# A change to a kernel

A Trainium2 kernel in raw Bass. Each change is traced through the code before it is run; then its result is given, and at the end why.

## The inputs

From the reference program:

~~~python
kernel_name = 'mk_prb_d1_jaxref_r2_45f734'
_drawn_inputs = setup_inputs
def setup_inputs(seed: int=0):
    np.random.seed(seed)
    _w = jnp.asarray
    def _L0_attn_setup():
        import jax, jax.numpy as jnp
        import numpy as np
        NUM_HEADS = 16
        WINDOW = 64
        def _rel_pos_bias(rel_bias, window):
            coords = jnp.arange(window)
            rel = coords[:, None] - coords[None, :] + (window - 1)
            bias = rel_bias[rel]
            return jnp.transpose(bias, (2, 0, 1))
        key = jax.random.key(seed)
        ks = jax.random.split(key, 5)
        B, S, D = (8, 2048, 512)
        x = jax.random.normal(ks[0], (B, S, D), dtype=jnp.float32)
        qkv_w = jax.random.normal(ks[1], (D, 3 * D), dtype=jnp.float32) * (1.0 / np.sqrt(D))
        qkv_b = jnp.zeros((3 * D,), dtype=jnp.float32)
        proj_w = jax.random.normal(ks[2], (D, D), dtype=jnp.float32) * (1.0 / np.sqrt(D))
        proj_b = jnp.zeros((D,), dtype=jnp.float32)
        rel_bias = jax.random.normal(ks[3], (2 * WINDOW - 1, NUM_HEADS), dtype=jnp.float32) * 0.02
        return {'x': x, 'qkv_w': qkv_w, 'qkv_b': qkv_b, 'proj_w': proj_w, 'proj_b': proj_b, 'rel_bias': rel_bias}
    _L0_attn_in = _L0_attn_setup()
    def _L0_ffn_setup():
        import jax, jax.numpy as jnp
        import numpy as np
        B, T, C, H, E = (4, 1024, 512, 1024, 8)
        CAPACITY_FACTOR = 1.0
        key = jax.random.key(seed)
        ks = jax.random.split(key, 5)
        scale = 0.02
        return {'x': jax.random.normal(ks[0], (B, T, C), dtype=jnp.float32), 'Wg': jax.random.normal(ks[1], (E, C), dtype=jnp.float32) * scale, 'W1': jax.random.normal(ks[2], (E, H, C), dtype=jnp.float32) * scale, 'W2': jax.random.normal(ks[3], (E, C, H), dtype=jnp.float32) * scale, 'W3': jax.random.normal(ks[4], (E, H, C), dtype=jnp.float32) * scale}
    _L0_ffn_in = _L0_ffn_setup()
    _d = {'L0_attn_x': _L0_attn_in['x'], 'L0_attn_qkv_w': _L0_attn_in['qkv_w'], 'L0_attn_qkv_b': _L0_attn_in['qkv_b'], 'L0_attn_proj_w': _L0_attn_in['proj_w'], 'L0_attn_proj_b': _L0_attn_in['proj_b'], 'L0_attn_rel_bias': _L0_attn_in['rel_bias'], 'L0_ffn_Wg': _L0_ffn_in['Wg'], 'L0_ffn_W1': _L0_ffn_in['W1'], 'L0_ffn_W2': _L0_ffn_in['W2'], 'L0_ffn_W3': _L0_ffn_in['W3']}
    _x0 = _d['L0_attn_x']
    _d['L0_attn_x'] = jax.random.normal(jax.random.fold_in(jax.random.key(seed), 1), (2, 4096, 512), dtype=_x0.dtype)
    del _x0
    return _d
def setup_inputs(seed=0):
    import zlib
    import numpy as np
    out = dict(_drawn_inputs(seed))
    spreads = {'L0_attn_qkv_b': (0.0, 0.1), 'L0_attn_proj_b': (0.0, 0.1)}
    factors = {'L0_attn_rel_bias': 27.386,
     'L0_ffn_Wg': 8.0,
     'L0_ffn_W1': 8.0,
     'L0_ffn_W2': 8.0,
     'L0_ffn_W3': 8.0}
    for name, (base, spread) in spreads.items():
        noise = np.random.default_rng([zlib.crc32(name.encode()), seed]).standard_normal(out[name].shape)
        drawn = base * np.exp(spread * noise) if base else spread * noise
        out[name] = jnp.asarray(drawn.astype(out[name].dtype))
    for name, factor in factors.items():
        out[name] = (out[name] * factor).astype(out[name].dtype)
    return out
~~~

## The kernel

This version passes the check below. Parts that the changes do not touch are left out, as marked.

~~~python
from contextlib import ExitStack
import concourse.bass as bass
from concourse import mybir
from concourse.alu_op_type import AluOpType as ALU
ACT = mybir.ActivationFunctionType
AX = mybir.AxisListType
F32 = mybir.dt.float32
F32R = mybir.dt.float32r
BF16 = mybir.dt.bfloat16
I32 = mybir.dt.int32
U32 = mybir.dt.uint32
P = 128
N = 8192
C = 512
KC = C // P
T = 512
NCH = N // T
TT = T // P
# ... lines 19 to 21 left out
G = 4
# ... lines 23 to 37 left out
class Lists:
    def __init__(self, nc, ctx):
        def sb(name, shape, dt=F32):
            return ctx.enter_context(nc.sbuf_tensor(name, shape, dt))
        def sem(name):
            return ctx.enter_context(nc.semaphore(name))
# ... lines 44 to 52 left out
        self.x_in, self.x_res, self.xn = (sb(n, [P, TT, C]) for n in ("x_in", "x_res", "xn"))
        self.hot_b = self.xn[:, 0:2, :].bitcast(BF16).rearrange("p a (t b) -> p a t b", b=P)
        self.raw = [self.xn[:, 2:4, :].rearrange("p a b -> p (a b)"), sb("raw", [P, 1024])[:, :]]
        self.list_step = sem("list_step")
        self.values_ready, self.hot_ready, self.hot_mm, self.got_ready, self.idx_ready = (sem(n) for n in (
            "values_ready", "hot_ready", "hot_mm", "got_ready", "idx_ready"))
        self.w_in = [sem(f"w_in_{i}") for i in range(2)]
        self.xg_in, self.out_stored = sem("xg_in"), sem("out_stored")
# ... lines 61 to 95 left out
def expert_list(nc, dve, k, e, par, scattered=None):
# ... lines 97 to 100 left out
    v.scalar_tensor_tensor(k.idx_f[:, :], k.got[:, 1, :], float(P), k.got[:, 0, :], ALU.mult, ALU.add).then_inc(k.list_step, 1)
    v.tensor_tensor(k.got[:, 2, :], k.got[:, 2, :], k.got[:, 3, :], ALU.add).then_inc(k.list_step, 1)
    dve.wait_ge(k.list_step, STEPS * e + 3)
    v.tensor_copy(k.idx[par][:, :], k.idx_f[:, :]).then_inc(k.idx_ready, 1)
    v.tensor_tensor(k.weight[par][:, :], k.got[:, 2, :], k.got[:, 4, :], ALU.add).then_inc(k.list_step, 1)
# ... lines 106 to 111 left out
def attention_block(nc, d, lists):
    ctx = ExitStack()
    with ctx:
        def sb(name, shape, dt=F32):
            return ctx.enter_context(nc.sbuf_tensor(name, shape, dt))
        def sem(name):
            return ctx.enter_context(nc.semaphore(name))
        wqk_hi, wqk_lo = sb("wqk_hi", [P, 2 * G, KC, P], F32R), sb("wqk_lo", [P, 2 * G, KC, P], F32R)
# ... lines 120 to 123 left out
        qk_bias, v_bias, p_bias = sb("qk_bias", [P, 2 * G]), sb("v_bias", [P, C]), sb("p_bias", [P, C])
        ident, x_in, x_res, xn = lists.ident, lists.x_in, lists.x_res, lists.xn
# ... lines 126 to 129 left out
        k_diag = sb("k_diag", [P, T // W, G, W])
# ... lines 131 to 136 left out
        ot_hi, ot_lo = sb("ot_hi", [P, G, T], F32R), sb("ot_lo", [P, G, T], F32R)
        g_sb = sb("g_sb", [P, T])
# ... lines 139 to 149 left out
        RAW = [x_res[:, 0:2, :].rearrange("p a b -> p (a b)"), x_res[:, 2:4, :].rearrange("p a b -> p (a b)"),
               pn_sb[:, :, :, :].rearrange("p t h k -> p (t h k)")]
        ps = ctx.enter_context(nc.psum_tensor("ps", [P, 8, 512], F32))
        QB, KB, SP, OT = 0, 1, 2, 4
        V_BANK, P_BANK, X_BANK, G_BANK = (5, 6, 7, 5), (6, 7, 5, 6), (7, 5, 6, QB), 5
        LAST_BANK = (6, 7, 6, 7)
        SEARCH, TOTAL, POS_T, WGT_T = 5, 6, KB, QB
        s_bank = ps[:, SP:SP + 2, :].rearrange("p b (t h k) -> p (b t) h k", t=2, h=4)
        x_first_in, wg_in = sem("x_first_in"), sem("wg_in")
# ... lines 159 to 161 left out
        const_in = sem("const_in")
        raw_in = [sem(f"raw_in_{i}") for i in range(3)]
        raw_hi, raw_lo = sem("raw_hi"), sem("raw_lo")
        consts = sem("consts")
        x_loaded, xn_ready, xn_stored = sem("x_loaded"), sem("xn_ready"), sem("xn_stored")
        stat_ready, mv_ready, veps_ready, rstd_ready = sem("stat_ready"), sem("mv_ready"), sem("veps_ready"), sem("rstd_ready")
        xt_mm, xt_hi_ready, xt_ready = sem("xt_mm"), sem("xt_hi_ready"), sem("xt_ready")
        gate_mm, gate_sb_ready, gate_stored, scores_in = sem("gate_mm"), sem("gate_sb_ready"), sem("gate_stored"), sem("scores_in")
        top_rows, top_t_mm, top_row_ready, top_mm, top_ready = (sem(n) for n in (
            "top_rows", "top_t_mm", "top_row_ready", "top_mm", "top_ready"))
        exps_ready, select_step, part_counts, count_mm, gt_eq_ready, room_mm = (sem(n) for n in (
            "exps_ready", "select_step", "part_counts", "count_mm", "gt_eq_ready", "room_mm"))
        chosen_ready, base_mm, total_part, total_mm, pos_ready, wgt_ready, pos_t_mm, wgt_t_mm = (sem(n) for n in (
            "chosen_ready", "base_mm", "total_part", "total_mm", "pos_ready", "wgt_ready", "pos_t_mm", "wgt_t_mm"))
        wgt_copied, wgt_part_ready, wgt_rest_ready = sem("wgt_copied"), sem("wgt_part_ready"), sem("wgt_rest_ready")
        q_mm, k_mm, q_ready = sem("q_mm"), sem("k_mm"), sem("q_ready")
        ka_ready, kb_ready = sem("ka_ready"), sem("kb_ready")
        v_mm, v_ready = sem("v_mm"), sem("v_ready")
        s_mm, s_ready, max_ready, sub_ready = sem("s_mm"), sem("s_ready"), sem("max_ready"), sem("sub_ready")
        exp_ready, sum_ready, rec_ready, norm_ready = sem("exp_ready"), sem("sum_ready"), sem("rec_ready"), sem("norm_ready")
        pt_mm, pta_ready, ptb_ready = sem("pt_mm"), sem("pta_ready"), sem("ptb_ready")
# ... lines 183 to 188 stand in the diff
                ((wp_hi, wp_lo), "p a b -> p (a b)")))
            order = [(wqk, d["wqk"], 0), (wqk, d["wqk"], 1), (wv, d["wv"], 0), (wv, d["wv"], 1),
                     (wqk, d["wqk"], 2), (wqk, d["wqk"], 3), (wp, d["wp"], 0), (wp, d["wp"], 1)]
            for (hi, lo), src, u in order:
                c0 = slice(1024 * u, 1024 * (u + 1))
                yield src[:, c0], hi[:, c0], lo[:, c0]
        units = list(raw_units())
        Q0_SPLIT, V_SPLIT, ALL_SPLIT = 1, 4, len(units)
        block = ctx.enter_context(nc.Block())
        @block.sync
        def _(sp):
            sp.dma_start(x_in[:, 0:2, :], d["x"][0, :, 0:2, :]).then_inc(x_first_in, 16)
            sp.dma_start(x_in[:, 2:4, :], d["x"][0, :, 2:4, :]).then_inc(x_loaded, 16)
# ... lines 202 to 214 left out
            def keep_scores(c):
                sp.wait_ge(gate_sb_ready, c + 1)
                for j in range(4):
                    sp.dma_start(d["gate"][j, bass.ds(E * c, E), :], g_sb[32 * j:32 * j + E, :]).then_inc(gate_stored, 16)
            def load_x(c):
                sp.dma_start(x_in[:, :, :], d["x"][c]).then_inc(x_loaded, 16)
            def store_out(c):
                sp.wait_ge(out_ready, TT * (c + 1))
                sp.dma_start(d["out"][c], x_res[:, :, :]).then_inc(out_stored, 16)
                if not isinstance(c, int) or c < NCH - 1:
                    sp.wait_ge(out_stored, 16 * (c + 1))
            def load_res(c):
                sp.dma_start(x_res[:, :, :], d["x"][c]).then_inc(res_loaded, 16)
# ... lines 228 to 234 left out
            with sp.Fori(1, NCH - 2) as c:
# ... lines 236 to 240 left out
            keep_scores(NCH - 2)
            keep_xn(NCH - 1)
            terms, old = (gate_s, above, ties, upto), E * (NCH - 1)
            sp.wait_ge(gate_stored, 64 * (NCH - 1))
            for j, term in enumerate(terms):
                sp.dma_start(term[0:old, :], d["gate"][j, 0:old, :]).then_inc(scores_in, 16)
            store_out(NCH - 3)
            load_res(NCH - 2)
            sp.wait_ge(gate_sb_ready, NCH)
            for j, term in enumerate(terms):
                sp.dma_start(term[old:P, :], g_sb[32 * j:32 * j + E, :]).then_inc(scores_in, 16)
            store_out(NCH - 2)
            load_res(NCH - 1)
            sp.wait_ge(xn_stored, 16 * NCH)
            sp.wait_ge(xt_mm, KC * NCH)
            for u in range(2):
                sp.dma_start(lists.raw[u], d["w13"][0, u]).then_inc(lists.w_in[u], 16)
            store_out(NCH - 1)
        @block.gpsimd
        def _(pool):
# ... lines 261 to 268 left out
                nc.gpsimd.memset(pattern[:, j:j + 1], j + 1).then_inc(consts, 1)
            wide = dict(allow_small_or_imprecise_dtypes=True)
            nc.gpsimd.iota(lists.iota_b[:, :], [[1, P]], 0, 0, **wide).then_inc(consts, 1)
            nc.gpsimd.iota(lists.iota_a[:, :], [[1, NS]], 0, 0, **wide).then_inc(consts, 1)
            nc.gpsimd.iota(lists.iota_t[:, :], [[1, NT]], 0, 0, **wide).then_inc(consts, 1)
            nc.gpsimd.iota(lists.iota_p[:, :], [[0, 1]], 0, 1, **wide).then_inc(consts, 1)
            pool.wait_ge(consts, 10)
            nc.gpsimd.affine_select(out=ident[:, :], in_=ident[:, :], compare_op=ALU.not_equal, fill=1.0,
                                    base=0, pattern=[[-1, P]], channel_multiplier=1).then_inc(consts, 1)
            def layernorm_rstd(c):
                pool.wait_ge(veps_ready, c + 1)
                nc.gpsimd.tensor_tensor(rstd[:, :], veps[:, :], power[:, :], ALU.pow).then_inc(rstd_ready, 1)
            def residual(c):
# ... lines 282 to 324 stand in the diff
                act.wait_ge(raw_in[u % 3], 16 * (u // 3 + 1))
                nc.scalar.activation(units[u][1], RAW[u % 3], ACT.Copy).then_inc(raw_hi, 1)
            def xt_hi_part(c):
                for k in range(KC):
                    act.wait_ge(xt_mm, KC * c + k + 1)
                    nc.scalar.activation(xt_hi[:, k, :], ps[:, X_BANK[k], :], ACT.Copy).then_inc(xt_hi_ready, 1)
            def step(s, g, c, scores, qk, pv, next_x, both=False):
                if qk:
                    act.wait_ge(q_mm, s + 1)
                    if scores:
                        act.wait_ge(s_mm, 2 * s)
                    nc.scalar.activation(q_sb[:, :], ps[:, QB, :], ACT.Identity, bias=qk_bias[:, g:g + 1]).then_inc(q_ready, 1)
                if pv:
                    act.wait_ge(pt_mm, 2 * (s - 2) + 2)
                    if not isinstance(s, int) or s >= 3:
                        act.wait_ge(o_mm, s - 2)
                    for out, src in diagonal_blocks(0):
                        i = nc.scalar.activation(out, src, ACT.Copy)
                    i.then_inc(pta_ready, 1)
                    if both:
                        for out, src in diagonal_blocks(1):
                            i = nc.scalar.activation(out, src, ACT.Copy)
                        i.then_inc(ptb_ready, 1)
                if scores:
                    act.wait_ge(sub_ready, s)
# ... lines 350 to 356 stand in the diff
                        if h == 1:
                            i.then_inc(ka_ready, 1)
                        if h == 3:
                            i.then_inc(kb_ready, 1)
                if next_x:
                    xt_hi_part(c + 1)
                if pv:
                    act.wait_ge(o_mm, s - 1)
                    m = (g + 2) % G
                    if m == 0 and not (isinstance(s, int) and s < 6):
                        act.wait_ge(p_mm, TT * (c if g == 2 else c + 1))
                    nc.scalar.activation(ot_hi[:, m, :], ps[:, OT, :], ACT.Copy).then_inc(o_hi_ready, 1)
            def chunk(c, first=False):
                for g in range(G):
                    s = G * c + g
                    step(s, g, c, scores=not (first and g == 0), qk=True, pv=not (first and g < 2), next_x=(g == 3))
            split_hi(0)
            split_hi(1)
            xt_hi_part(0)
            for u in range(2, ALL_SPLIT):
                split_hi(u)
            act.wait_ge(const_in, 96)
            act.wait_ge(consts, 15)
# ... lines 380 to 386 stand in the diff
                    nc.scalar.activation(exps[:, :], gate_s[:, :], ACT.Exp, bias=top[:, 0:1]).then_inc(exps_ready, 1)
            step(G * NCH, 0, NCH, scores=True, qk=False, pv=True, next_x=False, both=True)
            step(G * NCH + 1, 1, NCH, scores=False, qk=False, pv=True, next_x=False, both=True)
            act.wait_ge(wgt_t_mm, 1)
            for e in range(E):
                i = nc.scalar.activation(lists.wgt[:, e, :].rearrange("p (c j) -> p c j", j=TT),
                                         ps[:, WGT_T, :].rearrange("p (j c e) -> p e c j", j=TT, e=E)[:, e], ACT.Copy)
            i.then_inc(wgt_copied, 1)
            act.wait_ge(wgt_copied, 1)
            for j in range(3):
# ... lines 397 to 402 stand in the diff
                pe.wait_ge(xn_ready, TT * (c + 1))
                for k in range(KC):
                    if isinstance(c, int) and c == 1 and k == 0:
                        pe.wait_ge(v_ready, TT)
                    if k < 3 and (not isinstance(c, int) or c >= 2):
                        pe.wait_ge(out_ready, TT * (c - 2) + k + 2)
                    if k == 3 and (not isinstance(c, int) or c >= 1):
                        pe.wait_ge(q_ready, G * c)
                    for t in range(TT):
                        i = nc.tensor.transpose(ps[:, X_BANK[k], P * t:P * (t + 1)], xn[:, t, P * k:P * (k + 1)], ident[:, :])
                    i.then_inc(xt_mm, 1)
            def gate(c):
                pe.wait_ge(xt_ready, KC * (c + 1))
# ... lines 416 to 451 left out
            def project_v(c, t, last=False):
                bank = (LAST_BANK if last else V_BANK)[t]
# ... lines 454 to 463 left out
            def probs_t(s):
                pe.wait_ge(norm_ready, s + 1)
                if isinstance(s, int) and s == G * NCH - 1:
# ... lines 467 to 476 left out
            def pv(s, m):
                pe.wait_ge(pta_ready, s + 1)
                pe.wait_ge(ptb_ready, s + 1)
                if not isinstance(s, int) or s >= 1:
                    pe.wait_ge(o_ready, s)
                for t in range(TT):
                    for h in range(4):
                        col = HD * (4 * m + h)
                        i = nc.tensor.matmul(ps[HD * h:HD * (h + 1), OT, P * t:P * (t + 1)],
                                             v_sb[:, t, col:col + HD], pt_diag[:, t, h, :], start=True, stop=True)
                i.then_inc(o_mm, 1)
            def project_out(c, t, last=False):
                bank = (LAST_BANK if last else P_BANK)[t]
# ... lines 490 to 500 stand in the diff
                    i = split3(nc, ps[:, bank, :], ot_hi[:, k, P * t:P * (t + 1)], ot_lo[:, k, P * t:P * (t + 1)],
                               wp_hi[:, k, :], wp_lo[:, k, :], k == 0, k == KC - 1)
                i.then_inc(p_mm, 1)
            def chunk(c, first=False):
                s = G * c
                if not first:
                    scores(s - 1)
                if first:
                    pe.wait_ge(wg_in, 16)
                    gate(c)
                    pe.wait_ge(raw_lo, Q0_SPLIT)
                pe.wait_ge(xt_ready, KC * (c + 1))
                project_q(s, 0)
                if not first:
                    probs_t(s - 2)
                project_k(s, 0)
                if not first:
# ... lines 518 to 525 left out
                if not first:
# ... lines 527 to 529 left out
                if not first:
# ... lines 531 to 537 left out
                if not first:
# ... lines 539 to 545 left out
                if not first:
# ... lines 547 to 550 left out
                project_k(s + 3, 3)
                xt(c + 1)
                pv(s + 1, 1)
            def row_matmul(out, lhs, rhs):
                return nc.tensor.matmul(out, lhs, rhs, start=True, stop=True)
            def count(i):
                pe.wait_ge(part_counts, i + 1)
                row_matmul(ps[:, SEARCH, 0:3], same[:, :], cnt[:, :]).then_inc(count_mm, 1)
            def last_chunk():
                c, s = NCH - 1, G * (NCH - 1)
                scores(s - 1)
                gate(c)
                project_q(s, 0)
                probs_t(s - 2)
# ... lines 565 to 574 stand in the diff
                count(1)
                pe.wait_ge(top_row_ready, 1)
                row_matmul(ps[:, SEARCH, P:P + 1], top_row[0:1, :], one[0:1, 0:1]).then_inc(top_mm, 1)
                for t in range(TT):
                    project_v(c, t, last=True)
                    count(2 + t)
                scores(s + 1)
                count(6)
                for t in range(TT):
                    project_out(c - 1, t, last=True)
                    count(7 + t)
                project_q(s + 2, 2)
                count(11)
                probs_t(s)
                project_k(s + 2, 2)
                count(12)
# ... lines 591 to 593 left out
                count(13)
                project_q(s + 3, 3)
                count(14)
                probs_t(s + 1)
                project_k(s + 3, 3)
                count(15)
                pv(s + 1, 1)
                scores(s + 3)
                pe.wait_ge(gt_eq_ready, 2)
                row_matmul(ps[:, SEARCH, 0:1], same[:, :], cnt[:, 0:1]).then_inc(room_mm, 1)
                row_matmul(ps[:, SEARCH, 1:2], earlier[:, :], cnt[:, 1:2]).then_inc(room_mm, 1)
                probs_t(s + 2)
                pv(s + 2, 2)
                pe.wait_ge(chosen_ready, 1)
                row_matmul(ps[:, SEARCH, 2:3], earlier[:, :], cnt[:, 2:3]).then_inc(base_mm, 1)
                pe.wait_ge(ka_ready, G * NCH)
                pe.wait_ge(kb_ready, G * NCH)
                pe.wait_ge(pos_ready, 1)
                for t in range(TT):
                    i = nc.tensor.transpose(ps[:, POS_T, P * t:P * (t + 1)], pos[:, P * t:P * (t + 1)], ident[:, :])
# ... lines 614 to 620 stand in the diff
                for t in range(TT):
                    i = nc.tensor.transpose(ps[:, WGT_T, P * t:P * (t + 1)], exps[:, P * t:P * (t + 1)], ident[:, :])
                i.then_inc(wgt_t_mm, 1)
                for t in range(TT):
                    project_out(c, t, last=True)
                    if t == 1:
                        for g in range(GROUPS):
                            compact(nc, pe, lists, ps[:, SEARCH, :], 0, g)
            pe.wait_ge(consts, 15)
            xt(0)
            chunk(0, first=True)
            with pe.Fori(1, NCH - 1) as c:
                chunk(c)
            last_chunk()
        @block.vector
        def _(dve):
# ... lines 637 to 640 left out
            def layernorm_stats(c):
# ... lines 642 to 656 left out
                nc.vector.tensor_scalar(veps[:, :], mv[:, :, 1], EPS, None, ALU.add).then_inc(veps_ready, 1)
# ... lines 658 to 670 left out
            def gate_rows(c):
# ... lines 672 to 674 left out
                nc.vector.tensor_copy(g_sb[:, :], ps[:, G_BANK, :]).then_inc(gate_sb_ready, 1)
            def scale_and_bias(s, m):
                for b in range(2):
                    dve.wait_ge(s_mm, 2 * s + b + 1)
                    if b == 0 and (not isinstance(s, int) or s >= 1):
                        dve.wait_ge(exp_ready, s)
                    nc.vector.scalar_tensor_tensor(
                        s_sb[:, 2 * b:2 * b + 2, :, :].rearrange("p t h k -> p t (h k)"),
                        ps[:, SP + b, :].rearrange("p (t n) -> p t n", t=2), SCALE,
                        rel[:, 4 * m:4 * m + 4, :].rearrange("p h k -> p (h k)").unsqueeze(1).to_broadcast([P, 2, 4 * W]),
                        ALU.mult, ALU.add).then_inc(s_ready, 1)
                dve.wait_ge(s_ready, 2 * s + 2)
                nc.vector.tensor_reduce(s_max[:, :], s_sb[:, :, :, :].rearrange("p t h k -> p (t h) k"), AX.X, ALU.max).then_inc(max_ready, 1)
            def normaliser(s):
                dve.wait_ge(exp_ready, s + 1)
                nc.vector.tensor_reduce(s_sum[:, :], p_sb[:, :, :, :].rearrange("p t h k -> p (t h) k"), AX.X, ALU.add).then_inc(sum_ready, 1)
                dve.wait_ge(sum_ready, s + 1)
# ... lines 692 to 702 stand in the diff
                if not isinstance(s, int) or s >= 1:
                    dve.wait_ge(o_mm, s)
                for out, src in diagonal_blocks(1):
                    i = nc.vector.tensor_copy(out, src)
                i.then_inc(ptb_ready, 1)
            def k_part(s, g):
                dve.wait_ge(k_mm, s + 1)
                for h in (2, 3):
                    r = slice(HD * h, HD * (h + 1))
                    i = nc.vector.tensor_scalar(k_diag[r, :, h, :], ps[r, KB, :].rearrange("p (w k) -> p w k", k=W),
                                                qk_bias[r, G + g:G + g + 1], None, ALU.add)
                i.then_inc(kb_ready, 1)
            def v_part(c, t, last=False):
                if t == 0 and (not isinstance(c, int) or c >= 1):
                    dve.wait_ge(o_mm, G * c)
                dve.wait_ge(v_mm, TT * c + t + 1)
                nc.vector.tensor_tensor(v_sb[:, t, :], ps[:, (LAST_BANK if last else V_BANK)[t], :], v_bias[:, :],
                                        ALU.add).then_inc(v_ready, 1)
            def o_lo_part(s, m):
                dve.wait_ge(o_hi_ready, s + 1)
                nc.vector.tensor_tensor(ot_lo[:, m, :], ps[:, OT, :], ot_hi[:, m, :].bitcast(F32), ALU.subtract).then_inc(o_ready, 1)
            def chunk(c, first=False):
                s = G * c
                if not first:
                    scale_and_bias(s - 1, 3)
                    probs_t_part(s - 2)
                    normaliser(s - 1)
                k_part(s, 0)
                if first:
                    v_part(c, 0)
                    v_part(c, 1)
                else:
                    o_lo_part(s - 2, 2)
                    gate_rows(c)
                layernorm_stats(c + 1)
                scale_and_bias(s, 0)
                if not first:
                    probs_t_part(s - 1)
                normaliser(s)
                k_part(s + 1, 1)
                layernorm_apply(c + 1)
                if not first:
                    o_lo_part(s - 1, 3)
                for t in range(2 if first else 0, TT):
                    v_part(c, t)
                scale_and_bias(s + 1, 1)
                if not first:
                    for t in range(TT - 1):
                        finish_rows(c - 1, t)
                probs_t_part(s)
                normaliser(s + 1)
                k_part(s + 2, 2)
                o_lo_part(s, 0)
                if not first:
                    finish_rows(c - 1, TT - 1)
                scale_and_bias(s + 2, 2)
                probs_t_part(s + 1)
                normaliser(s + 2)
                k_part(s + 3, 3)
                xt_lo_part(c + 1)
                o_lo_part(s + 1, 1)
# ... lines 764 to 772 left out
            def take_bits(i):
                dve.wait_ge(count_mm, i + 1)
                then(v.tensor_scalar(reach[:, :], ps[:, SEARCH, 0:3], float(CAP), 0.0, ALU.is_ge, ALU.add, accum_out=kept[:, :]))
                then(v.tensor_copy(kept_i[:, :], kept[:, :]))
                then(v.scalar_tensor_tensor(key[:, :], kept_i[:, :], 30 - 2 * i, key[:, :], ALU.logical_shift_left, ALU.bitwise_or))
            def search(i):
                if i > 0:
                    take_bits(i - 1)
                then(v.scalar_tensor_tensor(cand[:, :], pattern[:, :], 30 - 2 * i, key[:, 0:1].to_broadcast([P, 3]),
                                            ALU.logical_shift_left, ALU.bitwise_or))
                threshold_float()
                for j in range(3):
                    n = v.tensor_scalar(hits[:, j, :], gate_s[:, :], thr[:, j:j + 1].bitcast(F32), 0.0, ALU.is_ge, ALU.add,
                                        accum_out=cnt[:, j:j + 1])
                n.then_inc(part_counts, 1)
            def last_chunk():
# ... lines 789 to 803 stand in the diff
                v.tensor_copy(top_row[0:1, :].rearrange("p (c e) -> p c e", e=E),
                              top_e[0:1, :].unsqueeze(1).to_broadcast([1, NCH, E])).then_inc(top_row_ready, 1)
                search(1)
                o_lo_part(s - 1, 3)
                dve.wait_ge(top_mm, 1)
                v.tensor_scalar(top[:, :], ps[:, SEARCH, P:P + 1], -1.0, None, ALU.mult).then_inc(top_ready, 1)
                search(2)
                for t in range(TT):
                    v_part(c, t, last=True)
                    search(3 + t)
# ... lines 814 to 820 stand in the diff
                search(13)
                o_lo_part(s, 0)
                search(14)
                scale_and_bias(s + 2, 2)
                search(15)
                normaliser(s + 2)
                take_bits(15)
                then(v.tensor_copy(cand[:, :], key[:, 0:1].to_broadcast([P, 3])))
                threshold_float()
                bound = thr[:, 0:1].bitcast(F32)
                v.tensor_scalar(above[:, :], gate_s[:, :], bound, 0.0, ALU.is_gt, ALU.add, accum_out=cnt[:, 0:1]).then_inc(gt_eq_ready, 1)
                v.tensor_scalar(ties[:, :], gate_s[:, :], bound, 0.0, ALU.is_equal, ALU.add, accum_out=cnt[:, 1:2]).then_inc(gt_eq_ready, 1)
                o_lo_part(s + 1, 1)
                scale_and_bias(s + 3, 3)
                dve.wait_ge(gt_eq_ready, 2)
                then(v.tensor_tensor_scan(upto[:, :], ones_row[:, :], ties[:, :], 0.0, ALU.mult, ALU.add))
                dve.wait_ge(room_mm, 2)
                then(v.tensor_scalar(room[:, 0:1], ps[:, SEARCH, 0:1], -1.0, float(CAP), ALU.mult, ALU.add))
                then(v.tensor_tensor(room[:, 1:2], room[:, 0:1], ps[:, SEARCH, 1:2], ALU.subtract))
                then(v.scalar_tensor_tensor(ties[:, :], upto[:, :], room[:, 1:2], ties[:, :], ALU.is_le, ALU.mult))
                v.scalar_tensor_tensor(above[:, :], above[:, :], 1.0, ties[:, :], ALU.mult, ALU.add,
                                       accum_out=cnt[:, 2:3]).then_inc(chosen_ready, 1)
                normaliser(s + 3)
                dve.wait_ge(chosen_ready, 1)
                then(v.tensor_tensor_scan(upto[:, :], ones_row[:, :], above[:, :], 0.0, ALU.mult, ALU.add))
                dve.wait_ge(base_mm, 1)
                then(v.tensor_scalar(room[:, 0:1], ps[:, SEARCH, 2:3], -1.0 - N, None, ALU.add))
                then(v.scalar_tensor_tensor(upto[:, :], upto[:, :], room[:, 0:1], above[:, :], ALU.add, ALU.mult))
                v.tensor_scalar(pos[:, :], upto[:, :], float(N), None, ALU.add).then_inc(pos_ready, 1)
# ... lines 850 to 852 left out
                o_lo_part(s + 2, 2)
# ... lines 854 to 866 left out
                then(v.reciprocal(room[:, 1:2], room[:, 1:2]))
                v.tensor_scalar(exps[:, :], exps[:, :], room[:, 1:2], None, ALU.mult).then_inc(wgt_ready, 1)
                then(v.tensor_scalar(part_i[:, :], pos_i[:, :], 7, None, ALU.logical_shift_right))
                then(to_experts(lists.slot_a, part_i[:, :]))
                dve.wait_ge(xn_stored, 16 * NCH)
                dve.wait_ge(xt_mm, KC * NCH)
                slots_one_hot(nc, dve, lists, 0, 0)
                o_lo_part(s + 3, 3)
                slots_one_hot(nc, dve, lists, 0, 1)
                places_one_hot(nc, dve, lists, 0)
                dve.wait_ge(wgt_part_ready, 3)
                weights_one_hot(nc, dve, lists, 0)
                for g in range(2, GROUPS):
# ... lines 880 to 893 stand in the diff
            split_lo(1)
            xt_lo_part(0)
            for u in range(2, V_SPLIT):
                split_lo(u)
            gate_rows(0)
            for u in range(V_SPLIT, ALL_SPLIT):
                split_lo(u)
            dve.wait_ge(const_in, 96)
            dve.wait_ge(consts, 15)
            chunk(0, first=True)
            with dve.Fori(1, NCH - 1) as c:
                chunk(c)
            last_chunk()
def expert_block(nc, d, lists):
    ctx = ExitStack()
    with ctx:
        def sb(name, shape, dt=F32):
            return ctx.enter_context(nc.sbuf_tensor(name, shape, dt))
        def sem(name):
            return ctx.enter_context(nc.semaphore(name))
# ... lines 914 to 917 left out
        xg, y, ident = lists.x_in, lists.x_res, lists.ident
# ... lines 919 to 921 left out
        ps = ctx.enter_context(nc.psum_tensor("ps_e", [P, 8, 512], F32))
        DOWN, LISTS = 4, 7
        w_hi_ready, w_ready = sem("w_hi_ready"), sem("w_ready")
        xgt_mm, xgt_hi_ready, xgt_ready = sem("xgt_mm"), sem("xgt_hi_ready"), sem("xgt_ready")
        up1_mm, up3_mm, silu_ready, hm_ready = sem("up1_mm"), sem("up3_mm"), sem("silu_ready"), sem("hm_ready")
        h_hi_ready, h_ready = sem("h_hi_ready"), sem("h_ready")
        down_mm, y_mm, y_ready, scattered = sem("down_mm"), sem("y_mm"), sem("y_ready"), sem("scattered")
# ... lines 929 to 952 left out
        def _(pool):
# ... lines 954 to 957 left out
            def scatter(q, par, tile0):
                for t in range(TT):
# ... lines 960 to 963 left out
                    nc.gpsimd.indirect_dma_start(
                        out=d["out"], out_offset=bass.IndirectOffsetOnAxis(ap=lists.idx[par][:, tile0 + t:tile0 + t + 1], axis=0),
                        in_=y[:, t, :], in_offset=None, compute_op=ALU.add).then_inc(scattered, 16)
            pool.wait_ge(lists.out_stored, 16 * NCH)
            def expert(e, par, first=False, last=False):
                q = HALVES * e
                gather_half(q + 1, par, TT, e + 1)
                if not first:
# ... lines 972 to 975 left out
            expert(0, 0, first=True)
# ... lines 977 to 985 left out
        def _(act):
            def split_hi(e, u):
# ... lines 988 to 994 left out
                nc.scalar.activation(unit_views(u)[0], raw[u % 2], ACT.Copy).then_inc(w_hi_ready, 1)
            def xgt_hi_part(q):
                for k in range(KC):
                    act.wait_ge(xgt_mm, KC * q + k + 1)
                    nc.scalar.activation(xgt_hi[:, k, :], ps[:, k, :], ACT.Copy).then_inc(xgt_hi_ready, 1)
            def half(e, q, hf, par, splits, last=False):
                for m in range(FM):
# ... lines 1002 to 1012 left out
                    nc.scalar.activation(h_hi[:, m, :], hm[:, m % 2, :], ACT.Copy).then_inc(h_hi_ready, 1)
# ... lines 1014 to 1017 left out
                for t in range(TT):
                    act.wait_ge(y_mm, TT * q + t + 1)
                    if t == 0 and isinstance(q, int) and q == 0:
                        act.wait_ge(lists.out_stored, 16 * NCH)
# ... lines 1022 to 1024 left out
                    nc.scalar.activation(y[:, t, :], ps[:, DOWN + t, :], ACT.Copy, scale=weight[par][:, s:s + 1]).then_inc(y_ready, 1)
            def expert(e, par, first=False, last=False):
                q = HALVES * e
                half(e, q, 0, par, first_splits(0) if first else [(e, FM + i) for i in range(FM // 2)])
# ... lines 1029 to 1033 left out
            expert(0, 0, first=True)
# ... lines 1035 to 1099 left out
        def _(dve):
# ... lines 1101 to 1110 left out
            def half(q, splits, lists_of=None, first=False):
# ... lines 1112 to 1115 left out
                for m in range(FM):
                    n = FM * q + m
                    if lists_of is not None:
                        if m == 0 and not first:
                            slots_one_hot(nc, dve, lists, lists_of, 0)
                        if m == 0 and first:
# ... lines 1122 to 1132 left out
            def expert(e, par, first=False, last=False, second_next=True):
                q = HALVES * e
                half(q, first_splits(0) if first else [(e, FM + i) for i in range(FM // 2)], lists_of=None if last else e + 1, first=first)
# ... lines 1136 to 1148 left out
            expert(0, 0, first=True)
# ... lines 1150 to 1155 left out
def build_kernel(nc, x, wqk, wv, wp, wg, rel, qkb, vb, pb, same, earlier, w13, w2, out):
    ctx = ExitStack()
    with ctx:
        lists = Lists(nc, ctx)
        xn = nc.dram_tensor("xn_rows", [N, C], F32, kind="Internal").ap()
# ... lines 1161 to 1167 left out
def kernel(L0_attn_x, L0_attn_qkv_w, L0_attn_qkv_b, L0_attn_proj_w, L0_attn_proj_b, L0_attn_rel_bias,
# ... lines 1169 to 1182 left out
    arrays = {
        "x": x.reshape(N, C),
        "wqk": rows(L0_attn_qkv_w)[:, :, :2 * C].reshape(P, KC, 2, G, P).transpose(0, 3, 2, 1, 4).reshape(P, -1),
# ... lines 1186 to 1189 left out
        "qkb": qkv_b[:2 * C].reshape(2 * G, P).T,
# ... lines 1191 to 1205 left out
~~~

## The check

Each version is built for the chip and then run in the instruction-level simulator with its race detector on. The run must end, and the outputs must be finite and agree with the reference within bounds. A version can fail by a data race, a semaphore race, a deadlock, NaN or inf, wrong values, a read of memory that it has not written, or a refusal by the build. The simulator fills memory that was never written with NaN and refuses most reads of bytes that still belong to an earlier tile.

## Change 1, to the kernel above

~~~diff
--- before.py
+++ after.py
@@ -183,6 +183,7 @@
         o_mm, o_hi_ready, o_ready = sem("o_mm"), sem("o_hi_ready"), sem("o_ready")
         p_mm, out_ready, out_stored = sem("p_mm"), sem("out_ready"), lists.out_stored
         res_loaded, res_ready = sem("res_loaded"), sem("res_ready")
+        rows_copied = sem("rows_copied")
         def raw_units():
             wqk, wv, wp = ([w[...].rearrange(r) for w in ws] for ws, r in (
                 ((wqk_hi, wqk_lo), "p g a b -> p (g a b)"), ((wv_hi, wv_lo), "p a b -> p (a b)"),
@@ -282,43 +283,65 @@
                 pool.wait_ge(res_loaded, 16 * (c + 1))
                 nc.gpsimd.tensor_tensor(x_res[:, :, :], x_res[:, :, :],
                                         p_bias[:, :].unsqueeze(1).to_broadcast([P, TT, C]), ALU.add).then_inc(res_ready, 1)
-            def softmax(s):
+            def finish_rows(c, t):
+                if t == 0:
+                    pool.wait_ge(res_ready, c + 1)
+                pool.wait_ge(rows_copied, TT * (c - NCH + 2) + t + 1)
+                nc.gpsimd.tensor_tensor(x_res[:, t, :], g_sb[:, :], x_res[:, t, :], ALU.add).then_inc(out_ready, 1)
+            def subtract_max(s):
                 pool.wait_ge(max_ready, s + 1)
                 nc.gpsimd.tensor_tensor(s_sb[:, :, :, :], s_sb[:, :, :, :],
                                         s_max[:, :].rearrange("p (t h) -> p t h", t=TT).unsqueeze(3)
                                         .to_broadcast([P, TT, 4, W]), ALU.subtract).then_inc(sub_ready, 1)
+            def normalise(s):
                 pool.wait_ge(rec_ready, s + 1)
                 if not isinstance(s, int) or s >= 1:
                     pool.wait_ge(pt_mm, 2 * s)
                 nc.gpsimd.tensor_tensor(pn_sb[:, :, :, :], p_sb[:, :, :, :],
                                         s_rec[:, :].rearrange("p (t h) -> p t h", t=TT).unsqueeze(3)
                                         .to_broadcast([P, TT, 4, W]), ALU.mult).then_inc(norm_ready, 1)
-            def chunk(c, first=False, last=False):
+            def softmax(s):
+                subtract_max(s)
+                normalise(s)
+            def chunk(c, first=False):
                 if not first:
                     softmax(G * c - 1)
-                if not last:
-                    layernorm_rstd(c + 1)
+                layernorm_rstd(c + 1)
                 softmax(G * c)
                 if not first:
                     pool.wait_ge(const_in, 96)
                     residual(c - 1)
                 softmax(G * c + 1)
                 softmax(G * c + 2)
+            def last_chunk():
+                c, s = NCH - 1, G * (NCH - 1)
+                softmax(s - 1)
+                softmax(s)
+                residual(c - 1)
+                subtract_max(s + 1)
+                for t in range(TT):
+                    finish_rows(c - 1, t)
+                normalise(s + 1)
+                softmax(s + 2)
+                softmax(s + 3)
+                residual(c)
             pool.wait_ge(consts, 15)
             layernorm_rstd(0)
             pool.wait_ge(raw_lo, ALL_SPLIT)
             chunk(0, first=True)
             with pool.Fori(1, NCH - 1) as c:
                 chunk(c)
-            chunk(NCH - 1, last=True)
-            softmax(G * NCH - 1)
-            residual(NCH - 1)
+            last_chunk()
             for j in range(2):
                 pool.wait_ge(wgt_part_ready, j + 1)
                 nc.gpsimd.tensor_tensor(lists.wgt[:, :, :], lists.wgt[:, :, :], lists.wgt_parts[:, :, :, j], ALU.subtract).then_inc(wgt_rest_ready, 1)
+            finish_rows(NCH - 1, 0)
+            finish_rows(NCH - 1, 1)
             pool.wait_ge(xn_ready, TT * NCH)
             pool.wait_ge(lists.idx_ready, 1)
             gather(nc, pool, lists, d["xn_rows"], 0, 0)
+            finish_rows(NCH - 1, 2)
+            finish_rows(NCH - 1, 3)
         @block.scalar
         def _(act):
             def split_hi(u):
@@ -350,7 +373,7 @@
                     nc.scalar.activation(p_sb[:, :, :, :], s_sb[:, :, :, :], ACT.Exp).then_inc(exp_ready, 1)
                 if qk:
                     act.wait_ge(k_mm, s + 1)
-                    for h in range(4 if both else 2):
+                    for h in range(4 if both and g > 0 else 2):
                         r = slice(HD * h, HD * (h + 1))
                         i = nc.scalar.activation(k_diag[r, :, h, :], ps[r, KB, :].rearrange("p (w k) -> p w k", k=W),
                                                  ACT.Identity, bias=qk_bias[r, G + g:G + g + 1])
@@ -380,7 +403,15 @@
             chunk(0, first=True)
             with act.Fori(1, NCH - 1) as c:
                 chunk(c)
+            def copy_rows(c, t):
+                act.wait_ge(p_mm, TT * c + t + 1)
+                act.wait_ge(out_ready, TT * c + t)
+                nc.scalar.activation(g_sb[:, :], ps[:, LAST_BANK[t], :], ACT.Copy).then_inc(rows_copied, 1)
             for g in range(G):
+                if g == 2:
+                    act.wait_ge(scores_in, 128)
+                    for t in range(TT):
+                        copy_rows(NCH - 2, t)
                 step(G * (NCH - 1) + g, g, NCH - 1, scores=True, qk=True, pv=True, next_x=False, both=True)
                 if g == 2:
                     act.wait_ge(top_ready, 1)
@@ -397,6 +428,8 @@
                 if j >= 1:
                     act.wait_ge(wgt_rest_ready, j)
                 nc.scalar.activation(lists.wgt_parts[:, :, :, j], lists.wgt[:, :, :], ACT.Copy).then_inc(wgt_part_ready, 1)
+            for t in range(TT):
+                copy_rows(NCH - 1, t)
         @block.tensor
         def _(pe):
             def xt(c):
@@ -490,11 +523,11 @@
                 if t == 0:
                     pe.wait_ge(o_ready, G * (c + 1))
                     if isinstance(c, int) and c == NCH - 1:
-                        pe.wait_ge(out_ready, TT * c)
+                        pe.wait_ge(rows_copied, TT)
                     else:
                         pe.wait_ge(v_ready, TT * (c + 2))
                 elif last and t >= 2:
-                    pe.wait_ge(out_ready, TT * c + t - 1)
+                    pe.wait_ge(rows_copied, TT * (c - NCH + 2) + t - 1)
                 elif t == 3:
                     pe.wait_ge(out_ready, TT * c + 1)
                 for k in range(KC):
@@ -565,10 +598,10 @@
                 project_k(s, 0)
                 pv(s - 2, 2)
                 scores(s)
+                count(0)
                 project_q(s + 1, 1)
                 probs_t(s - 1)
                 project_k(s + 1, 1)
-                count(0)
                 pe.wait_ge(top_rows, 1)
                 nc.tensor.transpose(ps[0:1, SEARCH, P:2 * P], top[:, 0:1], ident[:, :]).then_inc(top_t_mm, 1)
                 pv(s - 1, 3)
@@ -614,7 +647,7 @@
                 i.then_inc(pos_t_mm, 1)
                 probs_t(s + 3)
                 pe.wait_ge(total_part, 1)
-                pe.wait_ge(out_ready, TT * c)
+                pe.wait_ge(rows_copied, TT)
                 row_matmul(ps[:, TOTAL, 0:1], same[:, :], esum[:, :]).then_inc(total_mm, 1)
                 pv(s + 3, 3)
                 pe.wait_ge(wgt_ready, 1)
@@ -692,11 +725,11 @@
                 if not isinstance(s, int) or s >= 1:
                     dve.wait_ge(norm_ready, s)
                 nc.vector.reciprocal(s_rec[:, :], s_sum[:, :]).then_inc(rec_ready, 1)
-            def finish_rows(c, t, last=False):
+            def finish_rows(c, t):
                 if t == 0:
                     dve.wait_ge(res_ready, c + 1)
                 dve.wait_ge(p_mm, TT * c + t + 1)
-                nc.vector.tensor_tensor(x_res[:, t, :], ps[:, (LAST_BANK if last else P_BANK)[t], :], x_res[:, t, :],
+                nc.vector.tensor_tensor(x_res[:, t, :], ps[:, P_BANK[t], :], x_res[:, t, :],
                                         ALU.add).then_inc(out_ready, 1)
             def probs_t_part(s):
                 dve.wait_ge(pt_mm, 2 * s + 2)
@@ -789,15 +822,16 @@
                 c, s = NCH - 1, G * (NCH - 1)
                 scale_and_bias(s - 1, 3)
                 gate_rows(c)
-                normaliser(s - 1)
-                o_lo_part(s - 2, 2)
-                scale_and_bias(s, 0)
                 dve.wait_ge(scores_in, 128)
                 then(v.tensor_tensor(gate_s[:, :], gate_s[:, :], above[:, :], ALU.add))
                 then(v.tensor_tensor(ties[:, :], ties[:, :], upto[:, :], ALU.add))
                 then(v.tensor_tensor(gate_s[:, :], gate_s[:, :], ties[:, :], ALU.add))
+                k_part(s, 0)
+                search(0)
+                normaliser(s - 1)
+                o_lo_part(s - 2, 2)
+                scale_and_bias(s, 0)
                 v.tensor_reduce(top[:, :], gate_s[:, :], AX.X, ALU.max).then_inc(top_rows, 1)
-                search(0)
                 normaliser(s)
                 dve.wait_ge(top_t_mm, 1)
                 then(v.tensor_reduce(top_e[0:1, :], ps[0:1, SEARCH, P:2 * P].rearrange("p (c e) -> p e c", e=E), AX.X, ALU.max))
@@ -814,7 +848,6 @@
                 scale_and_bias(s + 1, 1)
                 search(7)
                 for t in range(TT):
-                    finish_rows(c - 1, t, last=True)
                     search(8 + t)
                 search(12)
                 normaliser(s + 1)
@@ -880,14 +913,10 @@
                     slots_one_hot(nc, dve, lists, 0, g)
                 take_sums(nc, dve, lists, ps[:, SEARCH, :], 0)
                 expert_list(nc, dve, lists, 0, 0)
-                finish_rows(c, 0, last=True)
-                finish_rows(c, 1, last=True)
                 places_one_hot(nc, dve, lists, 1)
                 weights_one_hot(nc, dve, lists, 1)
                 slots_one_hot(nc, dve, lists, 1, 0)
                 slots_one_hot(nc, dve, lists, 1, 1)
-                finish_rows(c, 2, last=True)
-                finish_rows(c, 3, last=True)
             layernorm_stats(0)
             layernorm_apply(0)
             split_lo(0)
~~~

### Trace

1. Hunks in order.
 - New semaphore `rows_copied`.
 - Pool: `finish_rows` adds `g_sb` into `x_res[:, t, :]` and raises `out_ready`. `softmax` splits into `subtract_max` and `normalise`. A new `last_chunk` appears, and the last four `finish_rows` stand around the gather.
 - Scalar: with `both`, group 0 writes heads 0 and 1 of `k_diag` only. `copy_rows` moves banks 6/7 to `g_sb`, before step g=2 and at the end.
 - Tensor: three waits turn from `out_ready` to `rows_copied`, and `count(0)` moves up behind `scores(s)`.
 - Vector: loses `last` in `finish_rows` and its eight last calls. It gains `k_part(s, 0)`, and `search(0)` moves ahead of `normaliser(s - 1)`.

2. Who owns `g_sb` when the first copy writes it? `gate_rows(NCH-1)` wrote it, and four DMAs on SP read it after `gate_sb_ready` reaches NCH. Together with the four DMAs of older rows they bring `scores_in` to 8*16 = 128. Scalar waits `scores_in, 128` before the first `copy_rows`, and that is the full count, so the DMA reads have finished. `[P, T]` is 512 fp32, the same as one bank and one row of `x_res`. SBUF operands on Pool are legal, and Pool no longer needs PSUM because Scalar reads the bank.

3. The hand-over with NCH = 16, TT = 4. For c = 14:
 - `copy_rows(14, 0)` waits `p_mm` 57 and `out_ready` 56, then `rows_copied` becomes 1.
 - Pool waits `rows_copied` 4*(14-16+2)+0+1 = 1, adds, and `out_ready` becomes 57.
 - `copy_rows(14, 1)` waits `out_ready` 57, so `g_sb` has been read. This continues to `rows_copied` 4 and `out_ready` 60.

 For c = 15, t = 0 the copy waits `out_ready` 60 and Pool waits `rows_copied` 5. The last are 8 and 64. `store_out(14)` waits 60 and `store_out(15)` waits 64, so the counts agree.

4. Can `out_ready` now be met by two engines' increments in doubt? Vector's last increment is `finish_rows(13, 3)` in the loop, giving 56. Pool's first follows `rows_copied` 1, which follows Scalar's wait for 56. All Vector increments therefore come before any Pool one.

5. Banks 6 and 7.
 - `project_out(14, 0)` waits `v_ready` 64, so all reads of the last V are done.
 - t = 2 waits `rows_copied` 1, which frees bank 6. t = 3 waits 2, which frees bank 7.
 - `total_mm` writes bank 6 after `rows_copied` 4.
 - `project_out(15, 0)` waits `o_ready` 64, raised by `o_lo_part(s + 3, 3)`, which stands behind the reciprocal of the total. It also waits `rows_copied` 4.
 - t = 2 then waits 5 and t = 3 waits 6.

 Every reuse here is fenced by whole bank, which satisfies the Trainium skill's PSUM page: it asks for a guard by bank × quadrant, with by bank as the simple version.

6. `x_res`: `residual(14)` waits `res_loaded` 240, and Pool's `finish_rows` at t = 0 waits `res_ready` 15 even though it is on the same engine. `load_res(15)` follows `store_out(14)` and its `out_stored` wait, then `residual(15)` waits 256. The dropped `const_in` wait was already passed in earlier chunks by the same queue.

7. Vector lost its `p_mm` waits. Does `o_lo_part(s, 0)` now overwrite `ot_lo[:, 0]` while `project_out(14)` still reads it? It waits `o_hi_ready, s + 1`, raised in Scalar's step g=2. There m = 0, so `act.wait_ge(p_mm, TT * c)` = 60 stands in front of it. All four projections are done first.

8. `k_diag` for s = 60. Scalar writes heads 0 and 1 and raises `ka_ready`; Vector's `k_part(s, 0)` writes heads 2 and 3 and raises `kb_ready`. No head is missed, and `range(2)` never reaches h == 3. They read different quadrants of bank KB, which the PSUM page allows at once. The old `k_diag` was read by `scores(s - 1)`, ahead of `project_k(s, 0)` on the Tensor queue, whose `k_mm` Vector awaits; matmuls complete in program order. Scalar's next `kb_ready` increment needs `k_mm` s+2, from a projection behind `scores(s)`. The waits inside `scores` are left out.

9. `count(0)` and bank 5, which is also `G_BANK`. `count(0)` waits `part_counts` 1, set by `search(0)`. Vector reached that only after `scores_in` 128, which needed `gate_rows` complete, so the gate read precedes the write. The transpose of `top` writes columns P to 2P of the same bank, and Vector reads only after `top_t_mm`. Then `search(1)` reads columns 0 to 2. Tensor's next write there is `count(1)`, held by `part_counts` 2 until that search is over. A start flag clears bits and leaves the earlier counts intact.

10. `search(0)` reads `gate_s` after its three `then` adds, the last being the complete sum. `top` is reduced later from the same finished `gate_s`. The declarations of `hits`, `key` and `cnt` are left out, so any sharing of their bytes cannot be judged.

11. Cycle at the start of `last_chunk`?
 - Vector passes `scale_and_bias(s - 1, 3)` and `gate_rows`, and SP's `store_out(13)` needs only 56.
 - `k_part` needs `project_k(s, 0)`, which stands behind `probs_t(s - 2)`, whose `norm_ready` s-1 comes from Pool's loop.
 - `scores(s)` then gets `kb_ready`, and `count(0)` gets `search(0)`.
 - Vector's `normaliser(s - 1)` needs the exponent in Scalar's step g=0, which needs `subtract_max(s - 1)`, already fed.
 - `probs_t(s - 1)` follows. `top_rows` needs `scores(s)` and `exp_ready` s, both ahead.

 No loop closes here.

12. Cycle around the copies? Scalar stops before step g=2 until `p_mm` 60. `project_out(14, 0)` needs `o_ready` 60 (from `o_lo_part(s - 1, 3)`, fed by step g=1) and `v_ready` 64. `count(7)` to `count(10)` need searches 7 to 10, and Vector no longer waits there for rows. Pool's `subtract_max(s + 1)` needs `scale_and_bias(s + 1, 1)`, fed by `scores(s + 1)` before the projections and by the exponent of s in step g=1. It then finishes rows and lets copies 1 to 3 go. Only afterwards does `normalise(s + 1)` need step g=2's exponent, which Scalar then gives. `normaliser(s + 1)` stands behind `search(12)`, which needs `count(11)` only.

13. The end. Pool's two weight subtractions alternate with Scalar's three parts, then Scalar copies. `project_out(15, 1)` precedes `compact`, so Pool's rows 0 and 1 finish without the list. `idx_ready` then needs `compact`, which depends on Vector and the weight parts, already made. The gather comes next, then rows 2 and 3. Scalar's copy 3 waits `out_ready` 63, raised by row 2 behind the gather, and no gather input needs it. In Vector the removed rows leave `expert_list` next to `places_one_hot(…, 1)`. Their lost `p_mm` waits were for projections that `compact` or `g_sb` guard otherwise; the helper bodies are left out.

14. The riskiest new access is the single `g_sb` shared by DMA, Scalar and Pool. `act.wait_ge(scores_in, 128)` and `act.wait_ge(out_ready, TT * c + t)` close it. No printed line leads to a failure. What remains open is unseen aliasing of the search scratch. The forecast is a pass.

Verdict before the run: it passes the check (chance of passing: 85 in 100).

### Result

The version passed the check.

## Why change 1 passed

A near version failed with a data race:

~~~text
RaceCondition: Single-core race (core 0)
READ(x_res) without proper synchronization with prior op WRITE(x_res) which is Pool instruction #173, but this READ is only synchronized with Pool instructions through #171.
Prior Instruction I-288 :  PL TensorTensor wait:S[res_loaded]>=240 out=[dt.float32@x_res_set:[[2048, 128], [1, 2048]]] in=[dt.float32@x_res_set:[[2048, 128], [1, 2048]], dt.float32@p_bias_set:[[512, 128], [0, 4], [1, 512]]] op=AluOpType.add  update:S[res_ready]++1
[cut]
~~~

From that version to this one:

~~~diff
--- before.py
+++ after.py
@@ -285,4 +285,6 @@
                                         p_bias[:, :].unsqueeze(1).to_broadcast([P, TT, C]), ALU.add).then_inc(res_ready, 1)
             def finish_rows(c, t):
+                if t == 0:
+                    pool.wait_ge(res_ready, c + 1)
                 pool.wait_ge(rows_copied, TT * (c - NCH + 2) + t + 1)
                 nc.gpsimd.tensor_tensor(x_res[:, t, :], g_sb[:, :], x_res[:, t, :], ALU.add).then_inc(out_ready, 1)
~~~

The change moves the last `finish_rows` from Vector to Pool, where `residual` also runs. `residual(14)` writes all of `x_res`, and `finish_rows(14, 0)` reads it on the same queue. The line that keeps this right is `pool.wait_ge(res_ready, c + 1)` at t = 0, which waits for 15, the increment raised by that `residual`. For c = 15 it waits for 16.

The near version lacks only this wait. Its message names the prior write: the Pool TensorTensor with `S[res_loaded]>=240` and `update:S[res_ready]++1`, which is `residual(14)`, since 16 * 15 = 240. The reading instruction is cut off; likely it is `finish_rows(14, 0)`. Its other wait, `rows_copied` 1, comes from Scalar after `p_mm`, `out_ready` and `scores_in`, none of which follows that `residual`.

The deciding rule is the message's: program order on Pool does not order a write and a later read. The Trainium skill's GPSIMD page states a narrower hazard, for partitions that a different core wrote. Both operands here cover partitions 0 to 127 from start 0, so each core rereads its own share. The page therefore does not show harm on a chip; not run there. In the kernel before the change, Vector's `dve.wait_ge(res_ready, c + 1)` gave the order.

The trace in hindsight. The forecast was right. Step 6 decided the point: it found that `finish_rows` at t = 0 "waits `res_ready` 15 even though it is on the same engine", but did not say that the wait is necessary, and step 14 put the greatest risk on `g_sb` instead. The semaphore values in steps 2 to 7 recount correctly, among them `scores_in` 128, `rows_copied` 1 to 8 and `out_ready` 56 to 64.

Step 10 left open the aliasing of the search scratch, and step 13 leaned on helper bodies that are left out; step 8 did the same for the waits inside `scores`. The pass shows that none of these fails in the simulator.

To carry over. When an operation moves to the engine that also produces its input, keep the semaphore wait on that producer: here the checker did not accept Pool's queue order between `residual` and `finish_rows`.
